# A change to a kernel

A Trainium2 kernel in raw Bass. Each change is traced through the code before it is run; then its result is given, and at the end why.

## The kernel

This version passes the check below. Parts that the changes do not touch are left out, as marked.

~~~python
from contextlib import ExitStack, contextmanager
import numpy as np
import concourse.bass as bass
from concourse import mybir
F32 = mybir.dt.float32
F32R = mybir.dt.float32r
I32 = mybir.dt.int32
ACT = mybir.ActivationFunctionType
ALU = mybir.AluOpType
AX = mybir.AxisListType
ds = bass.ds
P = 128
# ... lines 13 to 28 left out
BC = BH * BD
# ... lines 30 to 38 left out
    def __init__(self, engine, sem, start=0):
        self.engine, self.sem, self.start, self.n = engine, sem, start, 0
# ... lines 41 to 75 left out
def by_token(dram, n):
    return dram[ds(n, 1)].rearrange("a (t p) c -> p (a t) c", p=P)
def by_channel(dram, n):
    return dram[ds(n, 1)].rearrange("a p k t -> p (a k) t")
# ... lines 80 to 92 left out
def rest_of(nc, rest, x, high):
    return nc.vector.tensor_tensor(rest, x, high.bitcast(F32), ALU.subtract)
THREE = ((1, 0), (0, 0), (0, 1))
RING = 4
# ... lines 97 to 108 left out
def down_pe(nc, pe, s, slot, h, d, j, hidden, ps_d, hs_ready, down_done):
    pe.wait_ge(hs_ready, s + 3)
# ... lines 111 to 122 left out
def high_act(nc, act, s, slot, raw, h, h_ready, down_done, hh_ready):
    act.wait_ge(h_ready, s + 3)
    act.wait_ge(down_done, s + 1)
    nc.scalar.copy(h[0][:, slot, :], raw[:, slot % 2, :]).then_inc(hh_ready, 1)
def product_dve(nc, dve, s, slot, ps_u, gelu, raw, gelu_ready, hs_ready, h_ready):
    dve.wait_ge(gelu_ready, s + 1)
    dve.wait_ge(hs_ready, s + 1)
    nc.vector.tensor_tensor(raw[:, slot % 2, :], gelu[:, slot % 2, :], ps_u[slot % 2][:, :], ALU.mult).then_inc(h_ready, 1)
def rest_dve(nc, dve, s, slot, raw, h, hh_ready, hs_ready):
    dve.wait_ge(hh_ready, s + 1)
    rest_of(nc, h[1][:, slot, :], raw[:, slot % 2, :], h[0][:, slot, :]).then_inc(hs_ready, 1)
HB_E = I_E // P
# ... lines 135 to 141 left out
PIECES = 2 * KC + HB_E // RING
class Mixture:
    def __init__(self, nc, ctx, tag, rounds_before, scores, slot_token, slot_weight, row_sems):
# ... lines 145 to 150 left out
        self.ident = s.sb("ident", [P, P])
# ... lines 152 to 160 left out
        self.raw = s.sb("raw", [P, 2, T])
        self.h = [s.sb(f"h_{part}", [P, RING, T], F32R) for part in ("high", "rest")]
# ... lines 163 to 182 left out
        self.w_in = [s.sem(f"{m}_in") for m in "gud"]
# ... lines 184 to 198 left out
    def piece(self, q, m):
        which, n = (m // KC, m % KC) if m < 2 * KC else (2, m - 2 * KC)
# ... lines 201 to 203 left out
        i = slice(n * RING * C, (n + 1) * RING * C)
        return self.whole[2][:, 0, i], parts[0][:, q, 0, i], parts[1][:, q, 0, i]
def load_weights(sp, mix, e, m, dram):
    sp.dma_start(mix.whole[m][:, :, :].rearrange("p k i -> p (k i)"), dram[ds(e, 1)].rearrange("a p k i -> p (a k i)")).then_inc(mix.w_in[m], 16)
def high_weights_act(nc, act, mix, e, q, m):
    if m in (0, KC, 2 * KC):
        act.wait_ge(mix.w_in[m // KC], 16 * e + 16)
    w, high, _ = mix.piece(q, m)
    nc.scalar.copy(high, w).then_inc(mix.w_high, 1)
def rest_weights(ops, engine, mix, e, q, m):
    w, high, rest = mix.piece(q, m)
    engine.wait_ge(mix.w_high, PIECES * e + m + 1)
    ops.tensor_tensor(rest, w, high.bitcast(F32), ALU.subtract).then_inc(mix.w_split, 1)
def transpose_rows_pe(nc, pe, mix, i, q, e, k):
    if k == 0:
        pe.wait_ge(mix.gathered[q], mix.START_ROWS + DONE * i + DONE)
    pe.wait_ge(mix.x_split, KC * e + KC + k)
    for t in range(CT):
        last = nc.tensor.transpose(mix.ps_x[:, t * P:(t + 1) * P], mix.xg[:, q, t, k * P:(k + 1) * P], mix.ident[:, :])
    last.then_inc(mix.x_T, 1)
def high_rows_act(nc, act, mix, e, q, k):
    act.wait_ge(mix.x_T, KC * e + k + 1 + KC)
    nc.scalar.copy(mix.xs[0][:, q, k, :], mix.ps_x[:, :]).then_inc(mix.x_high, 1)
def rest_rows_dve(nc, dve, mix, e, q, k):
    dve.wait_ge(mix.x_high, KC * e + k + 1)
    rest_of(nc, mix.xs[1][:, q, k, :], mix.ps_x[:, :], mix.xs[0][:, q, k, :]).then_inc(mix.x_split, 1)
def slot_of(mix, k, r):
    return mix.partsT[:, k, :, :].rearrange("p t (b e) -> p (t b) e", e=E)[:, :, ds(r, 1)]
def hits_dve(nc, mix, ch, r):
    mine = mix.mine
    ch.link(nc.vector.tensor_tensor(mine[:, :, :, :].rearrange("p m a c -> p m (a c)"), slot_of(mix, 0, r).to_broadcast([P, NT * B, HITS]),
                                    mix.halves[:, :].unsqueeze(1).to_broadcast([P, NT * B, HITS]), ALU.is_equal))
    for k in range(3):
        part = mix.token[:, :].unsqueeze(2) if k == 0 else mix.weight[:, k - 1, :, ds(r, 1)]
        nc.vector.tensor_tensor(mix.value[:, :, :, k, :], mine[:, :, :, :], part.unsqueeze(3).to_broadcast([P, NT * B, 2, CT]),
                                ALU.mult).then_inc(mix.value_ready, 1)
def hot_dve(nc, mix, r, quarter):
    m = slice(M * quarter, M * quarter + M)
    nc.vector.tensor_tensor(mix.onehot[:, m, :], slot_of(mix, 1, r)[:, m, :].to_broadcast([P, M, LOW]),
                            mix.iota[:, 0:LOW].unsqueeze(1).to_broadcast([P, M, LOW]), ALU.is_equal).then_inc(mix.hot_ready, 1)
def find_pe(nc, pe, mix, r, quarter):
    if quarter == 0:
        pe.wait_ge(mix.value_ready, 3 * r + 3)
        if not (isinstance(r, int) and r == 0):
            pe.wait_ge(mix.list_ready, r)
    pe.wait_ge(mix.hot_ready, QUARTERS * r + quarter + 1)
    for m in range(M * quarter, M * quarter + M):
        last = nc.tensor.matmul(mix.ps_f, mix.value[:, m, :, :, :].rearrange("p a v c -> p (a v c)"), mix.onehot[:, m, :],
                                start=(m == 0), stop=(m == NT * B - 1))
    if quarter == QUARTERS - 1:
        last.then_inc(mix.found_ready, 1)
def take_dve(nc, dve, mix, r):
    dve.wait_ge(mix.found_ready, r + 1)
    nc.vector.tensor_copy(mix.found[:, :], mix.ps_f).then_inc(mix.found_taken, 1)
def place_slots_pe(nc, pe, mix, r):
    pe.wait_ge(mix.found_taken, r + 1)
    for a in range(2):
        last = nc.tensor.matmul(mix.ps_s[LOW * a:LOW * a + LOW, :, :].rearrange("p v c -> p (v c)"), mix.found[:, :],
                                mix.ident[0:COLS, 3 * CT * a:3 * CT * a + 3 * CT], start=True, stop=True)
    last.then_inc(mix.listed, 1)
def lists_dve(nc, dve, mix, ch, r):
    dve.wait_ge(mix.listed, r + 1)
    token, weight = [x[:, ds(r, 1), :].rearrange("p a c -> p (a c)") for x in (mix.slot_token, mix.slot_weight)]
    ch.link(nc.vector.tensor_copy(token, mix.ps_s[:, 0, :]))
    ch.link(nc.vector.tensor_copy(weight, mix.ps_s[:, 1, :]))
    nc.vector.tensor_tensor(weight, weight, mix.ps_s[:, 2, :], ALU.add).then_inc(mix.list_ready, 1)
def take_index_pool(nc, pool, mix, use, e, q):
    nc.gpsimd.tensor_copy(mix.index[use][:, q, :], mix.slot_token[:, ds(e, 1), :].rearrange("p a c -> p (a c)")).then_inc(mix.index_ready[use], 1)
    hold(pool, mix.index_ready[use], e + 1, mix.held)
def gather_pool(nc, pool, mix, rows_xn, q, t):
    nc.gpsimd.indirect_dma_start(mix.xg[:, q, t, :], None, rows_xn, bass.IndirectOffsetOnAxis(mix.index[0][:, q, t:t + 1], 0),
                                 bounds_check=B * T - 1).then_inc(mix.gathered[q], 16)
LISTS = 3
# ... lines 277 to 283 stand in the diff
    STEPS = HB * B
    assert HB == RING and SEARCH == 2 * RANK
    rows_xn = xn_d.rearrange("b t c -> (b t) c")
    with ExitStack() as ctx:
        s = Store(nc, ctx, tag)
        st, thr, ident, ps_c = mix.st, mix.thr, mix.ident, mix.ps_c
        assert KC * T == CT * C
        g, u = [[part[:, 1, :, 0:I_S] for part in parts] for parts in (mix.g, mix.u)]
        d = [part[:, 1, 0, 0:HB * C].rearrange("p (j c) -> p j c", c=C) for part in mix.d]
        gT, uT = [w[:, :, :].rearrange("p k i -> p (k i)")[:, 0:KC * I_S].rearrange("p (k i) -> p k i", k=KC) for w in mix.whole[0:2]]
        dT = mix.whole[2][:, 0, 0:HB * C].rearrange("p (j c) -> p j c", c=C)
        x, xs, gelu, raw, h = mix.eo, mix.xs, mix.gelu, mix.raw, mix.h
        ps_g, ps_u, ps_d = mix.ps_g, mix.ps_u, mix.ps_d
        xT = [mix.xg[:, p, :, :].rearrange("p t c -> p (t c)").rearrange("p (k x) -> p k x", k=KC) for p in range(2)]
        same = s.sb("same", [P, P])
        before = s.sb("before", [P, P])
        bits = s.sb("bits", [P, len(BITS)], I32)
        cand = s.sb("cand", [P, 1])
        got = s.sb("got", [P, 1])
        work = s.sb("work", [P, T])
        count = s.sb("count", [P, 1])
        need = s.sb("need", [P, 1])
        offset = s.sb("offset", [P, 1])
        search = (st, thr, bits, cand, got, work, count, ps_c)
        sel, pos = [mix.partsT[:, k, :, :].rearrange("p t r -> p (t r)") for k in range(2)]
        ones = mix.weight[:, 0, :, :].rearrange("p m e -> p (m e)")
        equal = mix.weight[:, 1, :, :].rearrange("p m e -> p (m e)")
        posi = mix.weight[:, :, :, :].rearrange("p k m e -> p k (m e)").bitcast(I32)
        parts = mix.partsT[:, :, :, :].rearrange("p k t r -> p k (t r)")
        table_in = s.sem("table_in")
        const_in = s.sem("const_in")
        st_ready = s.sem("st_ready")
        counted = s.sem("counted")
        summed = s.sem("summed")
        parts_ready = s.sem("parts_ready")
        parts_T = s.sem("parts_T")
        parts_taken = s.sem("parts_taken")
        own_in = [s.sem(f"own_in{m}") for m in range(3)]
        own_high = s.sem("own_high")
        own_split = s.sem("own_split")
        xT_in = [s.sem(f"xT_in{p}") for p in range(2)]
        x_in = [s.sem(f"x_in{p}") for p in range(2)]
        chain = s.sem("chain")
        t_high = s.sem("t_high")
        t_split = s.sem("t_split")
        gu_ready = s.sem("gu_ready")
        gelu_ready = s.sem("gelu_ready")
        h_ready = s.sem("h_ready")
        hh_ready = s.sem("hh_ready")
        hs_ready = s.sem("hs_ready")
        down_done = s.sem("down_done")
        d_taken = s.sem("d_taken")
        block = ctx.enter_context(s.programs())
        def own_piece(m):
            if m < 2 * KC:
                w, parts = ((gT, g), (uT, u))[m // KC]
                return w[:, m % KC, :], parts[0][:, m % KC, :], parts[1][:, m % KC, :]
            return [w[:, 2 * (m - 2 * KC):2 * (m - 2 * KC) + 2, :].rearrange("p j c -> p (j c)") for w in (dT, *d)]
        @block.sync
        def _(sp):
# ... lines 344 to 350 left out
            for tile, name in ((ident, "ident"), (same, "same"), (bits, "bits")):
                sp.dma_start(tile[:, :], const[name]).then_inc(table_in, 16)
# ... lines 353 to 356 left out
            for tile, name in ((before, "before"), (mix.iota, "iota"), (mix.token, "token")):
                sp.dma_start(tile[:, :], const[name]).then_inc(const_in, 16)
            for m in range(3):
                sp.wait_ge(own_split, (KC, 2 * KC, PIECES)[m])
# ... lines 361 to 372 left out
        def _(pe):
# ... lines 374 to 376 left out
            def turn_scores():
                pe.wait_ge(table_in, 16 * 3)
                for t in range(NT):
                    last = nc.tensor.transpose(mix.ps_x[:, t * P:(t + 1) * P], mix.scores[:, t, :, :].rearrange("p b e -> p (b e)"), ident[:, :])
                last.then_inc(st_ready, 1)
            def down(step, tiles):
# ... lines 383 to 385 left out
                pe.wait_ge(hs_ready, step + 3)
                return part_down_pe(nc, tiles, j, h, d, j, HB, ps_d)
            def places(step):
                r, at = (step - LISTS_AT) // 2, (step - LISTS_AT) % 2
                if step < RANK:
                    sum_pe(nc, pe, 2 * step + 1, same, count, ps_c, counted, summed)
                if step == RANK + 1:
                    sum_pe(nc, pe, SEARCH, same, count, ps_c, counted, summed)
                if step == RANK + 2:
                    pe.wait_ge(const_in, 16 * 3)
                    sum_pe(nc, pe, SEARCH + 1, before, count, ps_c, counted, summed)
                if step == RANK + 4:
                    sum_pe(nc, pe, SEARCH + 2, before, count, ps_c, counted, summed)
                if step == PARTS_AT:
                    pe.wait_ge(parts_ready, 1)
                    for k, ps in enumerate((mix.ps_x, mix.ps_r)):
                        for t in range(NT):
                            last = nc.tensor.transpose(ps[:, t * P:(t + 1) * P], parts[:, k, t * P:(t + 1) * P], ident[:, :])
# ... lines 404 to 407 left out
                    for quarter in range(QUARTERS):
                        find_pe(nc, pe, mix, r - 1, quarter)
                if 1 <= r <= LISTS and at == 1:
                    place_slots_pe(nc, pe, mix, r - 1)
            for step in range(STEPS):
                n, j = step // HB, step % HB
                if j == 0:
                    pe.wait_ge(t_split, KC * n + KC)
                xb = [part[:, n % 2, :, :] for part in xs]
                pe.wait_ge(h_ready, step + 1)
                half_hidden_pe(nc, xb, g, j, ps_g[j % 2])
                if step == 0:
                    turn_scores()
                    pe.wait_ge(own_split, 2 * KC)
                elif step < RANK:
                    sum_pe(nc, pe, 2 * step, same, count, ps_c, counted, summed)
                half_hidden_pe(nc, xb, u, j, ps_u[j % 2]).then_inc(gu_ready, 1)
                if step == 0:
                    sum_pe(nc, pe, 0, same, count, ps_c, counted, summed)
                if step == LAG:
                    pe.wait_ge(own_split, PIECES)
                if step >= LAG:
                    down(step - LAG, range(0, NT // 2))
                places(step)
                if step >= LAG:
                    down(step - LAG, range(NT // 2, NT)).then_inc(down_done, 1)
                if step >= ROWS_AT:
                    transpose_rows_pe(nc, pe, mix, 0, 0, 0, step - ROWS_AT)
            for step in range(STEPS - LAG, STEPS):
                down(step, range(NT)).then_inc(down_done, 1)
        @block.scalar
        def _(act):
            act.sem_inc(down_done, RING)
            def split_x(n):
                p = n % 2
                act.wait_ge(xT_in[p], 16 * (n // 2) + 16)
                for k in range(KC):
                    nc.scalar.copy(xs[0][:, p, k, :], xT[p][:, k, :]).then_inc(t_high, 1)
            def split_own(m):
                if m in (0, KC, 2 * KC):
                    act.wait_ge(own_in[m // KC], 16)
                w, high, _ = own_piece(m)
                nc.scalar.copy(high, w).then_inc(own_high, 1)
            for m in range(KC):
                split_own(m)
            split_x(0)
            for m in range(KC, PIECES):
                split_own(m)
            for step in range(STEPS):
                n, j = step // HB, step % HB
                gelu_act(nc, act, step, j, ps_g, gelu, gu_ready, h_ready, gelu_ready)
                if j == 0 and n + 1 < B:
                    split_x(n + 1)
                high_act(nc, act, step, j, raw, h, h_ready, down_done, hh_ready)
                if WEIGHTS_AT <= step < WEIGHTS_AT + PIECES:
                    high_weights_act(nc, act, mix, 0, 0, step - WEIGHTS_AT)
                if step >= ROWS_AT:
                    high_rows_act(nc, act, mix, 0, 0, step - ROWS_AT)
        @block.gpsimd
# ... lines 467 to 479 stand in the diff
                    if first % 2 == 0:
                        hold(pool, mix.list_ready, r + 1, mix.held)
                        take_index_pool(nc, pool, mix, 0, r, r)
                    for t in range(2 * (first % 2), 2 * (first % 2) + 2):
                        gather_pool(nc, pool, mix, rows_xn, r, t)
        @block.vector
        def _(dve):
            dve.sem_inc(h_ready, 2)
            dve.sem_inc(hs_ready, 2)
            ch = Chain(dve, chain)
            def split_own(m):
                w, high, rest = own_piece(m)
                dve.wait_ge(own_high, m + 1)
                rest_of(nc, rest, w, high).then_inc(own_split, 1)
            def total(of, op, scalar):
                nc.vector.tensor_scalar(work[:, :], of, scalar, None, op, op1=ALU.add, accum_out=count[:, :]).then_inc(counted, 1)
            def finish(n):
                p = n % 2
                dve.wait_ge(x_in[p], 16 * (n // 2) + 16)
                dve.wait_ge(down_done, RING + HB * n + HB)
                for t in range(NT):
                    nc.vector.tensor_tensor(x[:, p, t, :], x[:, p, t, :], ps_d[t // 2][:, t % 2, :], ALU.add).then_inc(d_taken, 1)
            def places(step):
                if step == RANK:
                    total(st[:, :], ALU.is_gt, thr[:, :])
                if step == RANK + 1:
                    dve.wait_ge(summed, SEARCH + 1)
                    ch.link(nc.vector.tensor_scalar(need[:, :], ps_c, -1.0, float(CAP), ALU.mult, ALU.add))
                    total(st[:, :], ALU.is_equal, thr[:, :])
                if step == RANK + 2:
                    dve.wait_ge(summed, SEARCH + 2)
                    ch.link(nc.vector.tensor_copy(offset[:, :], ps_c))
                    ch.link(nc.vector.tensor_scalar(equal, st[:, :], thr[:, :], None, ALU.is_equal))
                    ch.link(nc.vector.tensor_tensor_scan(pos, ones, equal, offset[:, :], ALU.mult, ALU.add))
                if step == RANK + 3:
                    ch.link(nc.vector.scalar_tensor_tensor(equal, pos, need[:, :], equal, ALU.is_le, ALU.mult))
                    ch.link(nc.vector.scalar_tensor_tensor(sel, st[:, :], thr[:, :], equal, ALU.is_gt, ALU.add))
                    total(sel, ALU.mult, 1.0)
                if step == RANK + 4:
                    dve.wait_ge(summed, SEARCH + 3)
                    ch.link(nc.vector.tensor_copy(offset[:, :], ps_c))
                    ch.link(nc.vector.tensor_tensor_scan(pos, ones, sel, offset[:, :], ALU.mult, ALU.add))
                    ch.link(nc.vector.tensor_tensor(pos, pos, sel, ALU.mult))
                    ch.link(nc.vector.tensor_scalar(pos, pos, -1.0, None, ALU.add))
                if step == RANK + 5:
                    ch.link(nc.vector.tensor_copy(posi[:, 0, :], pos))
                    ch.link(nc.vector.tensor_single_scalar(posi[:, 1, :], posi[:, 0, :], LOW - 1, ALU.bitwise_and))
                    ch.link(nc.vector.tensor_single_scalar(posi[:, 0, :], posi[:, 0, :], 6, ALU.arith_shift_right))
                    nc.vector.tensor_copy(parts, posi).then_inc(parts_ready, 1)
                if step == PARTS_AT:
                    dve.wait_ge(const_in, 16 * 3)
                    ch.mark(nc.vector.tensor_copy(mix.halves[:, :].rearrange("p (a c) -> p a c", a=2), mix.iota[:, 0:HITS].rearrange("p (c a) -> p a c", a=2)))
                    sc = mix.scores[:, :, :, :].rearrange("p t b e -> p (t b e)")
                    high, rest = [mix.weight[:, k, :, :].rearrange("p m e -> p (m e)") for k in range(2)]
                    ch.link(nc.vector.tensor_single_scalar(high.bitcast(I32), sc.bitcast(I32), HIGH_BITS, ALU.bitwise_and))
                    ch.link(nc.vector.tensor_tensor(rest, sc, high, ALU.subtract))
                if step == PARTS_AT + 1:
                    dve.wait_ge(parts_T, 1)
                    for k, ps in enumerate((mix.ps_x, mix.ps_r)):
                        nc.vector.tensor_copy(mix.partsT[:, k, :, :].rearrange("p t r -> p (t r)"), ps[:, :]).then_inc(parts_taken, 1)
                    dve.wait_ge(parts_taken, 2)
                r, at = (step - LISTS_AT) // 2, (step - LISTS_AT) % 2
                if step >= LISTS_AT and at == 0:
                    if 1 <= r <= LISTS:
                        take_dve(nc, dve, mix, r - 1)
                    if r < LISTS:
                        hits_dve(nc, mix, ch, r)
                        hot_dve(nc, mix, r, 0)
                if step >= LISTS_AT and at == 1:
                    if 1 <= r <= LISTS:
                        lists_dve(nc, dve, mix, ch, r - 1)
                    if r < LISTS:
                        for quarter in range(1, QUARTERS):
                            hot_dve(nc, mix, r, quarter)
            ch.mark(nc.vector.memset(thr[:, :], 0.0))
            ch.mark(nc.vector.memset(ones, 1.0))
            for m in range(KC):
                split_own(m)
            dve.wait_ge(t_high, KC)
            for k in range(KC):
                rest_of(nc, xs[1][:, 0, k, :], xT[0][:, k, :], xs[0][:, 0, k, :]).then_inc(t_split, 1)
            for m in range(KC, 2 * KC):
                split_own(m)
            dve.wait_ge(table_in, 16 * 3)
            ch.settle()
            ch.link(nc.vector.tensor_tensor(cand[:, :].bitcast(I32), thr[:, :].bitcast(I32), bits[:, 1:2], ALU.bitwise_or))
            dve.wait_ge(st_ready, 1)
            ch.link(nc.vector.tensor_copy(st[:, :], mix.ps_x[:, :]))
            total(st[:, :], ALU.is_ge, cand[:, :])
            for m in range(2 * KC, PIECES):
                split_own(m)
            for step in range(STEPS):
                n, j = step // HB, step % HB
                if step < RANK:
                    search_dve(nc, dve, ch, 2 * step, search, summed, counted)
# ... lines 575 to 585 stand in the diff
def expert_stage(nc, tag, mix, xn_d, gT_d, uT_d, dT_d, y_d):
    HB = HB_E
    AHEAD = 3
    UP = 2 * KC
    rows_xn = xn_d.rearrange("b t c -> (b t) c")
    rows_y = y_d.rearrange("b t c -> (b t) c")
    with ExitStack() as ctx:
        s = Store(nc, ctx, tag)
        ident, slot_weight = mix.ident, mix.slot_weight
        g, u, d, xg, xs, gelu, raw, h, eo = mix.g, mix.u, mix.d, mix.xg, mix.xs, mix.gelu, mix.raw, mix.h, mix.eo
        ps_x, ps_g, ps_u, ps_d = mix.ps_x, mix.ps_g, mix.ps_u, mix.ps_d
        w_in, w_high, w_split, x_T, x_high, x_split = mix.w_in, mix.w_high, mix.w_split, mix.x_T, mix.x_high, mix.x_split
        index_ready, held, gathered, added, y_out = mix.index_ready, mix.held, mix.gathered, mix.added, mix.y_out
        START_ROWS = mix.START_ROWS
        chain = s.sem("chain")
        gu_ready = s.sem("gu_ready")
        gelu_ready = s.sem("gelu_ready")
        h_ready = s.sem("h_ready")
        hh_ready = s.sem("hh_ready")
        hs_ready = s.sem("hs_ready")
        down_done = s.sem("down_done")
        d_taken = s.sem("d_taken")
        s.sems += mix.sems
        block = ctx.enter_context(s.programs())
        X_STEP = 4
        FOUND_STEP = 3
        TAKE_STEP = 7
        def pieces_at(j):
            return range(j, min(j + 1, PIECES))
        def every_expert(engine, expert):
            for e in range(2):
                expert(0, e)
            with engine.Fori(1, (E - AHEAD) // 2) as i:
                for q in range(2):
                    expert(i, q)
            for e in range((E - AHEAD) // 2 * 2, E):
                expert(e // 2, e % 2)
        def is_within(i, q, first, last):
            return not isinstance(i, int) or first <= 2 * i + q <= last
        @block.sync
        def _(sp):
            def next_loads(e):
                for m, last in enumerate((UP // 2, UP, PIECES)):
                    sp.wait_ge(w_split, PIECES * e + last)
                    load_weights(sp, mix, e + 1, m, (gT_d, uT_d, dT_d)[m])
            with nc.sync.Fori(0, E - 1) as e:
                next_loads(e)
        @block.gpsimd
        def _(pool):
            def gather(e, q):
                hold(pool, mix.list_ready, e + 1, held)
                take_index_pool(nc, pool, mix, 0, e, q)
                for t in range(CT):
                    gather_pool(nc, pool, mix, rows_xn, q, t)
            def step(i, q, more, first=False):
                e = 2 * i + q
                if more:
                    hold(pool, x_T, KC * e + 2 * KC, held)
                    gather(e + 2, q)
                if first and q == 0:
# ... lines 646 to 665 left out
        def _(pe):
            def down(e, q, j, step):
                if j == 0:
                    pe.wait_ge(w_split, PIECES * e + PIECES)
                    pe.wait_ge(d_taken, CT * e)
                by_block = [part[:, q, :, :].rearrange("p a (j c) -> p (a j) c", c=C) for part in d]
                down_pe(nc, pe, step, j % RING, h, by_block, j, HB, ps_d, hs_ready, down_done)
            def expert(i, q):
                e = 2 * i + q
                first, last = isinstance(e, int) and e == 0, isinstance(e, int) and e == E - 1
                pe.wait_ge(w_split, PIECES * e + UP)
# ... lines 677 to 694 left out
        def _(act):
            act.sem_inc(down_done, RING)
            def expert(i, q):
                e = 2 * i + q
                more = not (isinstance(e, int) and e == E - 1)
                for j in range(HB):
# ... lines 701 to 703 left out
                    for m in mine:
                        if m == UP:
                            act.wait_ge(down_done, RING + HB * e)
                        high_weights_act(nc, act, mix, e + 1, 1 - q, m)
                    high_act(nc, act, step, j % RING, raw, h, h_ready, down_done, hh_ready)
# ... lines 709 to 712 left out
        def _(dve):
            dve.sem_inc(h_ready, 2)
            dve.sem_inc(hs_ready, 2)
            def finish(e, q, i, early):
# ... lines 717 to 720 left out
                dve.wait_ge(down_done, RING + HB * e + HB)
# ... lines 722 to 725 left out
            def expert(i, q, early=False):
# ... lines 727 to 729 left out
                for j in range(HB):
                    step = HB * e + j
                    mine_at = pieces_at(j) if more else ()
                    product_dve(nc, dve, step, j, ps_u, gelu, raw, gelu_ready, hs_ready, h_ready)
                    for m in mine_at:
                        rest_weights(nc.vector, dve, mix, e + 1, 1 - q, m)
                    rest_dve(nc, dve, step, j % RING, raw, h, hh_ready, hs_ready)
# ... lines 737 to 784 left out
def window_stage(nc, tag, const, x_d, wqT_d, wkT_d, wvT_d, woT_d, gamma_d, bias_d, rows_in, y_d, post):
# ... lines 786 to 789 left out
    with ExitStack() as ctx:
# ... lines 791 to 794 left out
        ident = s.sb("ident", [P, P])
# ... lines 796 to 807 left out
        raw = s.sb("raw", [P, 2, BC])
# ... lines 809 to 817 left out
        w_whole = {"q": spare["q"].rearrange("p c t -> p (c t)").rearrange("p (k i) -> p k i", k=KC),
# ... lines 819 to 831 left out
        w_in = {kind: s.sem(f"w_in_{kind}") for kind in ("q", "k", "v")}
        ident_in = s.sem("ident_in")
# ... lines 834 to 901 left out
                return False
            return not isinstance(b, int) or 0 <= b < B
        def steps(order, b, t):
            for kind, k, off in order:
                at = tile_at(b, t, off)
                if exists(kind, *at):
                    yield kind, k, *at
        def rounds(engine, unit):
            for t in range(NT - 2, NT):
                unit(-1, t)
            for b in range(2):
                for t in range(NT):
                    unit(b, t)
            with engine.Fori(2, B - 1) as b:
                for t in range(NT):
                    unit(b, t)
            for t in range(NT):
                unit(B - 1, t)
            for t in range(2):
                unit(B, t)
        def number(b, t):
            return NT * b + t
        def reach(engine, sem, value):
            if not isinstance(value, int) or value > 0:
                engine.wait_ge(sem, value)
        def reach_alone(engine, sem, value):
            if not isinstance(value, int) or value > 0:
                hold(engine, sem, value, held)
        def qk_number(kind, k):
            return (2 if kind in ("k", "k_T") else 0) + k
        @block.sync
        def _(sp):
            def tokens(dram, b, t):
                return dram[ds(b, 1)].rearrange("a t c -> t (a c)")[t * P:(t + 1) * P, :]
            def load(b, t):
                w = number(b, t)
                reach_alone(sp, y_out[t], 16 * b)
                reach_alone(sp, yn_ready, w - NT + 1)
                sp.dma_start(x[:, t, :], tokens(x_d, b, t)).then_inc(x_in[t], 16)
            def store(b, t):
                w = number(b, t)
                reach_alone(sp, x_added, w + 1)
                sp.dma_start(tokens(y_d, b, t), x[:, t, :]).then_inc(y_out[t], 16)
            def store_normed(b, t):
                w = number(b, t)
                reach_alone(sp, yn_ready, w + 1)
                sp.dma_start(tokens(xn_d, b, t), yn[:, t, :]).then_inc(yn_out[t], 16)
            def store_turned(b, t):
                w = number(b, t)
                reach_alone(sp, ynT_copied, w + 1)
                sp.dma_start(by_channel(xnT_d, b)[:, :, t * P:(t + 1) * P], ynT[:, :, t * P:(t + 1) * P]).then_inc(ynT_out[t], 16)
            def unit(b, t):
                for kind, _, *at in steps(WINDOW_SYNC_ORDER, b, t):
                    if kind == "load":
                        if not isinstance(at[0], int) or at[0] > 0 or at[1] > 1:
                            load(*at)
                    elif kind == "store":
                        store(*at)
                    elif kind == "store_normed":
# ... lines 961 to 972 stand in the diff
            sp.dma_start(bias[:, :, :], bias_d).then_inc(bias_in, 16)
            sp.dma_start(gwT[:, :, :], gate_d).then_inc(gate_in, 16)
            rounds(nc.sync, unit)
            for t in range(NT):
                sp.wait_ge(y_out[t], 16 * B)
                sp.wait_ge(yn_out[t], 16 * B)
                sp.wait_ge(ynT_out[t], 16 * B)
        @block.tensor
        def _(pe):
            def bank_free(kind, k, b, t):
                w = number(b, t)
                if kind == "x":
                    pe.wait_ge(x_split, w + 1)
                elif kind in ("q", "k"):
                    pe.wait_ge(raw_taken, 4 * w + qk_number(kind, k) + 1)
                elif kind == "v":
                    pe.wait_ge(v_copied, 2 * w + k + 1)
                elif kind == "q_T":
                    pe.wait_ge(qT_copied, 2 * w + k + 1)
                elif kind == "k_T":
                    pe.wait_ge(kT_copied, 2 * w + k + 1)
                elif kind == "out":
                    pe.wait_ge(x_added, w + 1)
                elif kind == "xn_T":
                    pe.wait_ge(ynT_copied, w + 1)
                else:
                    pe.wait_ge(shifted, b + 1)
            def section(kind, k, b, t):
                w = number(b, t)
                if kind == "x":
                    pe.wait_ge(x_normed, w + 1)
                    for c in range(KC):
                        last = nc.tensor.transpose(ps_w[:, c * P:(c + 1) * P], xn[:, t % 2, c * P:(c + 1) * P], ident[:, :])
                    last.then_inc(filled["x"], 1)
                elif kind in ("q", "k", "v"):
                    pe.wait_ge(x_split, w + 1)
                    if isinstance(w, int) and w == 0 and k == 0:
                        pe.wait_ge(w_split, 1 + ("q", "k", "v").index(kind))
                    terms = [(c, x_part, w_part) for c in range(KC) for x_part, w_part in ((1, 0), (0, 0), (0, 1))]
                    for c, x_part, w_part in terms:
                        last = nc.tensor.matmul(ps_w[:, :], xs[x_part][:, t % 2, c, :], wT[kind][w_part][:, c, k * HW:(k + 1) * HW],
                                                start=((c, x_part, w_part) == terms[0]), stop=((c, x_part, w_part) == terms[-1]))
                    last.then_inc(filled["v" if kind == "v" else "qk"], 1)
                elif kind in ("q_T", "k_T"):
                    which = 0 if kind == "q_T" else 1
                    pe.wait_ge(normed_ready, 2 * w + which + 1)
                    for c in range(4):
                        last = nc.tensor.transpose(ps_w[:, c * P:(c + 1) * P], normed[:, which, (4 * k + c) * P:(4 * k + c + 1) * P], ident[:, :])
                    last.then_inc(filled["T"], 1)
                elif kind == "out":
                    pe.wait_ge(o_taken, 2 * w + 2)
                    if isinstance(w, int) and w == 0:
                        pe.wait_ge(wo_split, 1)
                    terms = [(c, o_part, w_part) for c in range(CH) for o_part, w_part in ((1, 0), (0, 0), (0, 1))]
                    for c, o_part, w_part in terms:
                        last = nc.tensor.matmul(ps_w[:, 0:C], oT[o_part][:, c, :], wo[w_part][:, c, :],
                                                start=((c, o_part, w_part) == terms[0]), stop=((c, o_part, w_part) == terms[-1]))
                    last.then_inc(filled["out"], 1)
                elif kind == "xn_T":
                    pe.wait_ge(yn_ready, w + 1)
                    for c in range(KC):
                        last = nc.tensor.transpose(ps_w[:, c * P:(c + 1) * P], yn[:, t, c * P:(c + 1) * P], ident[:, :])
# ... lines 1035 to 1055 left out
            def unit(b, t):
                for i, (kind, k, off) in enumerate(WINDOW_ORDER):
# ... lines 1058 to 1076 left out
                    elif kind == "probs_T":
                        pe.wait_ge(divided, 8 * w + k + 1)
                        reach(pe, copied, 8 * w + k - 1)
                        for r in range(2):
                            for c in range(lo, 2):
                                mm = nc.tensor.transpose(ps_p[k % 2][:, r, c, :], prob[:, 2 * (k % 4) + r, c * P:(c + 1) * P], ident[:, :])
# ... lines 1083 to 1094 left out
            pe.wait_ge(ident_in, 16)
            pe.wait_ge(gains_row, 1)
            for c in range(CH):
                turned = nc.tensor.transpose(ps_s[0][0][:, 0, c:c + 1], raw[0:1, 0, c * P:(c + 1) * P], ident[0:1, 0:1])
# ... lines 1099 to 1101 left out
        def _(act):
            def unit(b, t):
                for kind, k, *at in steps(WINDOW_SCALAR_ORDER, b, t):
# ... lines 1105 to 1109 left out
                    elif kind in ("q", "k"):
# ... lines 1111 to 1117 left out
                        nc.scalar.activation(square[:, :], raw[:, which, k * HW:(k + 1) * HW], ACT.Square, scale=BC ** -0.5, accum_out=ss[:, which, k:k + 1]).then_inc(squared, 1)
# ... lines 1119 to 1145 left out
            def split_weights(kind):
                act.wait_ge(w_in[kind], 16)
                for c in range(KC):
                    for half in (slice(0, HW), slice(HW, BC)):
                        nc.scalar.copy(wT[kind][0][:, c, half], w_whole[kind][:, c, half]).then_inc(w_high, 1)
# ... lines 1151 to 1162 left out
        def _(pool):
            nc.gpsimd.memset(minus_half[:, :], -0.5).then_inc(half_set, 1)
            pool.wait_ge(half_set, 1)
            def unit(b, t):
                for kind, k, *at in steps(WINDOW_POOL_ORDER, b, t):
# ... lines 1168 to 1176 left out
                    elif kind == "normed":
# ... lines 1178 to 1180 left out
                        nc.gpsimd.tensor_scalar(normed[:, k, :], raw[:, k, :], rrms[:, k:k + 1], 1.0, ALU.mult, ALU.mult).then_inc(normed_ready, 1)
# ... lines 1182 to 1192 left out
        def _(dve):
            def unit(b, t):
                for kind, k, *at in steps(WINDOW_VECTOR_ORDER, b, t):
# ... lines 1196 to 1206 left out
                    elif kind == "x_normed":
                        reach_alone(dve, x_rstd, w + 1)
                        reach_alone(dve, filled["x"], w - 1)
                        nc.vector.tensor_scalar(xn[:, p, :], x[:, at[1], :], mv[:, p, 0:1], rstd[:, p:p + 1], ALU.subtract, ALU.mult).then_inc(x_normed, 1)
# ... lines 1211 to 1216 left out
                    elif kind in ("q", "k"):
# ... lines 1218 to 1226 left out
                        nc.vector.tensor_copy(raw[:, which, k * HW:(k + 1) * HW], ps_w[:, :]).then_inc(raw_taken, 1)
# ... lines 1228 to 1270 left out
                    elif kind == "y_normed":
# ... lines 1272 to 1274 left out
                        nc.vector.tensor_scalar(yn[:, at[1], :], x[:, at[1], :], y_mv[:, p, 0:1], y_rstd[:, p:p + 1], ALU.subtract, ALU.mult).then_inc(yn_ready, 1)
                    elif kind == "gate":
# ... lines 1277 to 1280 left out
                        nc.vector.tensor_tensor(sm[:, :, :], logits, mx[:, :, :].to_broadcast([P, NT, E]), ALU.subtract).then_inc(shifted, 1)
# ... lines 1282 to 1289 left out
            def split_weights(kind):
                i = ("q", "k", "v").index(kind)
                for c in range(KC):
                    for j, half in enumerate((slice(0, HW), slice(HW, BC))):
                        dve.wait_ge(w_high, HALVES * KC * i + HALVES * c + j + 1)
                        rest = rest_of(nc, wT[kind][1][:, c, half], w_whole[kind][:, c, half], wT[kind][0][:, c, half])
# ... lines 1296 to 1302 left out
            def set_gains():
                dve.wait_ge(gamma_in, 16)
                nc.vector.tensor_tensor(raw[0:1, 0, :], raw[0:1, 0, :], raw[0:1, 1, :], ALU.mult).then_inc(gains_row, 1)
# ... lines 1306 to 1376 left out
        return sum(step[0] in kinds for step in relative_steps(b, g, RELATIVE_ORDER))
# ... lines 1378 to 1388 left out
        before = early + sum(count(n // NG, n % NG) for n in range(min(u, NG * B)))
# ... lines 1390 to 1392 left out
    before = early + sum(count(0, n) for n in range(NG)) - each + sum(count(1, n) for n in range(g))
# ... lines 1394 to 1400 left out
def relative_stage(nc, tag, const, x_d, wT_d, rows_d, table_d, base_d, bins_d, bins_base_d, vbase_d, scratch, proj_d, bias_d, gate_d, x1_d, xn_d, xnT_d, gates):
# ... lines 1402 to 1405 left out
    with ExitStack() as ctx:
        s = Store(nc, ctx, tag)
        ident = s.sb("ident", [P, P])
# ... lines 1409 to 1476 left out
        w_in = s.sem("w_in")
# ... lines 1478 to 1526 left out
        first_loads = ((ident, const["ident"]), (whole_table, table_d), (rows, rows_d), (whole_base, base_d))
        small_loads = ((upper, const["upper"]), (iota, const["iota"]), (number, const["token"]), (scale, const["row_scale"]),
# ... lines 1529 to 1564 left out
        def _(sp):
            sp.dma_start(xi[:, :, :], by_token(x_d, 0)).then_inc(xi_in, 16)
            for loads, sem in ((first_loads, const_in), (small_loads, small_in), (w_loads, w_in)):
                for tile, dram in loads:
                    sp.dma_start(tile[tuple(slice(None) for _ in tile.shape)], dram).then_inc(sem, 16)
# ... lines 1570 to 1640 left out
            for tile, dram in ((proj, proj_d), (bias, bias_d), (gwT, gate_d)):
                sp.dma_start(tile[tuple(slice(None) for _ in tile.shape)], dram).then_inc(late_in, 16)
# ... lines 1643 to 1695 left out
        def _(pe):
            pe.wait_ge(const_in, 16 * len(first_loads))
            pe.wait_ge(in_normed, 1)
            for c in range(KC):
                for t in range(NT):
                    last = nc.tensor.transpose(ps_s[0][:, c, t * P:(t + 1) * P], xi[:, t, c * P:(c + 1) * P], ident[:, :])
# ... lines 1702 to 1710 left out
            pe.wait_ge(w_in, 16 * len(w_loads))
            pe.wait_ge(set_up, 1)
            def fill(kind, b, g, k=0):
# ... lines 1714 to 1731 left out
                elif kind == "x_T":
                    pe.wait_ge(in_normed, b + 1)
                    for t in range(NT):
                        last = nc.tensor.transpose(ps_w[:, t * P:(t + 1) * P], xi[:, t, k * P:(k + 1) * P], ident[:, :])
                elif kind == "o_T":
                    wait_copied(pe, b, NG - 1, "out", range(1))
                    for t in range(NT):
                        last = nc.tensor.transpose(ps_w[:, t * P:(t + 1) * P], o[:, t, k * P:(k + 1) * P], ident[:, :])
# ... lines 1740 to 1746 left out
                elif kind == "y_T":
                    pe.wait_ge(yn_ready, b + 2)
                    for t in range(NT):
                        last = nc.tensor.transpose(ps_w[:, t * P:(t + 1) * P], yn[:, t, k * P:(k + 1) * P], ident[:, :])
# ... lines 1751 to 1760 left out
            def turn(kind, k, b, g):
# ... lines 1762 to 1766 left out
                if kind == "probs_T":
                    t, h = k // HG, k % HG
                    pe.wait_ge(exped, HG * tile_number(b, g, t) + h + 1)
                    for c in range(NT):
                        last = nc.tensor.transpose(bank[:, c * P:(c + 1) * P], prob[:, t % 2, h, 32 + c * P:32 + (c + 1) * P], ident[:, :])
                elif kind == "band":
                    pe.wait_ge(emptied, section(b, g, "s_neg") + 1)
                    for m in range(2):
                        t = 2 * k + m
                        for i in range(2):
                            by_head = bank[:, m * 2 * P:(m + 1) * 2 * P].rearrange("p (h x) -> p h x", h=HG)[:, :, 32 * i:32 * i + 32]
                            last = nc.tensor.transpose(by_head, summed[:, i, t * P:(t + 1) * P], ident[:, :])
                elif kind == "bins_T":
                    for t in range(2):
                        pe.wait_ge(bins_in[t], 16 * (2 * u + k + 1))
                    for m in range(4):
                        t, r = 2 * k + m % 2, m // 2
                        last = nc.tensor.transpose(bank[:, m * P:(m + 1) * P], bins[:, g % 2, t, 2 * r:2 * r + 2, :].rearrange("p h x -> p (h x)"), ident[:, :])
                else:
                    pe.wait_ge(emptied, section(b, g, "bins") + 1)
                    for t in range(NT):
                        last = nc.tensor.transpose(bank[:, t * P:(t + 1) * P], oT[:, t * P:(t + 1) * P], ident[:, :])
# ... lines 1789 to 2003 left out
        def _(dve):
# ... lines 2005 to 2017 left out
            def normed(end, to, rows, b, ready):
                hold(dve, rstd_ready[end], b + 1, held)
                for t in range(NT):
                    last = nc.vector.tensor_scalar(to[:, t, :], rows[:, t, :], mv[end][:, t, 0:1], rstd[end][:, t, :], ALU.subtract, ALU.mult)
# ... lines 2022 to 2053 left out
            for d in range(2):
                ch.mark(nc.vector.tensor_tensor(base[:, d].rearrange("p g h x -> p (g h x)"), table[:, d].rearrange("p g h x -> p (g h x)"),
                                                base[:, d].rearrange("p g h x -> p (g h x)"), ALU.subtract))
            for i in range(4):
                ch.mark(nc.vector.reduce_sum(at[:, i:i + 1], ident[:, :].rearrange("p (h r) -> p r h", r=32)[:, AD + i, :], AX.X))
            dve.wait_ge(small_in, 16 * len(small_loads))
            ch.mark(nc.vector.tensor_copy(residue_i[:, :], number[:, 0:1]))
            ch.mark(nc.vector.tensor_tensor(bins_w[:, :, :, :], bins_w[:, :, :, :], bins_b, ALU.subtract))
            for h in range(HG):
                ch.mark(nc.vector.tensor_tensor(v_step[:, :, h, 0:AD], vbase[:, 0, :].rearrange("p (g h d) -> p g h d", g=NG, h=HG)[:, :, h, :],
                                                vbase[:, 1, :].rearrange("p (g h d) -> p g h d", g=NG, h=HG)[:, :, h, :], ALU.subtract))
# ... lines 2065 to 2089 left out
            dve.wait_ge(w_in, 16 * len(w_loads))
# ... lines 2091 to 2106 left out
            def empty(kind, b, g, ch, k=0):
# ... lines 2108 to 2113 left out
                elif kind == "logits":
# ... lines 2115 to 2118 left out
                    last = nc.vector.tensor_tensor(sm[:, :, :], logits, mx[:, :, :].to_broadcast([P, NT, E]), ALU.subtract)
# ... lines 2120 to 2210 left out
def hybrid_block(nc, ins, out):
    def scratch(name, shape):
        return nc.dram_tensor(name, shape, F32, kind="Internal").ap()
    with ExitStack() as ctx:
        scores = ctx.enter_context(nc.sbuf_tensor("scores", [P, NT, B, E], F32))
        slot_token = ctx.enter_context(nc.sbuf_tensor("slot_token", [P, E, CT], I32))
        slot_weight = ctx.enter_context(nc.sbuf_tensor("slot_weight", [P, E, CT], F32))
# ... lines 2218 to 2236 left out
def constants():
# ... lines 2238 to 2264 left out
    return {
        "ident": np.eye(P, dtype=f),
# ... lines 2267 to 2343 left out
~~~

## The check

Each version is built for the chip and then run in the instruction-level simulator with its race detector on. The run must end, and the outputs must be finite and agree with the reference within bounds. A version can fail by a data race, a semaphore race, a deadlock, NaN or inf, wrong values, a read of memory that it has not written, or a refusal by the build. The simulator fills memory that was never written with NaN and refuses most reads of bytes that still belong to an earlier tile. The race detector takes semaphore waits and drains, with what follows from them, as order. Queue order serves between TensorE's matmuls and transposes, except in the row-tile case below; on another engine it does not order a compute instruction's write after an earlier compute instruction's read, whatever the distance. It also counts as data races, when nothing orders them, two engines on one PSUM bank and 32-partition quadrant, reads included; two matmuls from different row tiles of one tiling mode into one bank and quadrant; and two Pool instructions in which different Q7 cores both read or both write the same 16 partitions, the cores being counted from each operand's start partition. A wait on an engine's compute instruction covers its earlier compute instructions. Most reads of SBUF or PSUM bytes last written under another tensor's name are refused, padding included.

## Change 1, to the kernel above

~~~diff
--- before.py
+++ after.py
@@ -277,7 +277,8 @@
 RANK = SEARCH // 2
 PARTS_AT = RANK + 6
 LISTS_AT = RANK + 8
-WEIGHTS_AT = RANK + 1
+WEIGHTS_AT = RANK - 2 * RING
+RESTS_AT = RANK + 1
 ROWS_AT = HB_S * B - KC
 def shared_stage(nc, tag, const, mix, xnT_d, x_d, xn_d, own, experts, y_d):
     HB = HB_S
@@ -467,13 +468,16 @@
         def _(pool):
             for step in range(STEPS):
                 n, j = step // HB, step % HB
-                pool.wait_ge(hh_ready, step + 1)
-                nc.gpsimd.tensor_tensor(h[1][:, j, :], raw[:, j % 2, :], h[0][:, j, :].bitcast(F32), ALU.subtract).then_inc(hs_ready, 1)
+                if step < RESTS_AT:
+                    pool.wait_ge(hh_ready, step + 1)
+                    nc.gpsimd.tensor_tensor(h[1][:, j, :], raw[:, j % 2, :], h[0][:, j, :].bitcast(F32), ALU.subtract).then_inc(hs_ready, 1)
                 if j == 0 and n + 1 < B:
                     pool.wait_ge(t_high, KC * (n + 1) + KC)
                     for k in range(KC):
                         nc.gpsimd.tensor_tensor(xs[1][:, 1 - n % 2, k, :], xT[1 - n % 2][:, k, :], xs[0][:, 1 - n % 2, k, :].bitcast(F32),
                                                 ALU.subtract).then_inc(t_split, 1)
+                if WEIGHTS_AT <= step < WEIGHTS_AT + PIECES:
+                    rest_weights(nc.gpsimd, pool, mix, 0, 0, step - WEIGHTS_AT)
                 first = step - LISTS_AT - 3
                 if 0 <= first < 4:
                     r = first // 2
@@ -575,11 +579,11 @@
                 product_dve(nc, dve, step, j, ps_u, gelu, raw, gelu_ready, hs_ready, h_ready)
                 if step < RANK:
                     search_dve(nc, dve, ch, 2 * step + 1, search, summed, counted)
+                if step >= RESTS_AT:
+                    rest_dve(nc, dve, step, j, raw, h, hh_ready, hs_ready)
                 if j == LAG - 1 and n > 0:
                     finish(n - 1)
                 places(step)
-                if WEIGHTS_AT <= step < WEIGHTS_AT + PIECES:
-                    rest_weights(nc.vector, dve, mix, 0, 0, step - WEIGHTS_AT)
                 if step >= ROWS_AT:
                     rest_rows_dve(nc, dve, mix, 0, 0, step - ROWS_AT)
             finish(B - 1)
@@ -961,12 +965,13 @@
                         store_normed(*at)
                     else:
                         store_turned(*at)
+            sp.dma_start(ident[:, :], const["ident"]).then_inc(ident_in, 16)
             sp.dma_start(w_whole["q"], wqT_d).then_inc(w_in["q"], 16)
             for sem, value in rows_in:
                 sp.wait_ge(sem, value)
             load(0, 0)
             sp.dma_start(raw[0:1, :, :], gamma_d[0:1, :, :]).then_inc(gamma_in, 16)
-            for tile, dram, sem in ((ident, const["ident"], ident_in), (w_whole["k"], wkT_d, w_in["k"]), (w_whole["v"], wvT_d, w_in["v"])):
+            for tile, dram, sem in ((w_whole["k"], wkT_d, w_in["k"]), (w_whole["v"], wvT_d, w_in["v"])):
                 sp.dma_start(tile[tuple(slice(None) for _ in tile.shape)], dram).then_inc(sem, 16)
             load(0, 1)
             sp.dma_start(woT.rearrange("p a b -> p (a b)").rearrange("p (k c) -> p k c", k=CH), woT_d).then_inc(wo_in, 16)
~~~

### Trace

1. Hunks in order.
 - Constants: `WEIGHTS_AT` becomes `RANK - 2 * RING`, and `RESTS_AT = RANK + 1` is new.
 - Pool loop of the shared stage: the `h[1]` rest runs only for `step < RESTS_AT` (buffers `h`, `raw`; semaphores `hh_ready`, `hs_ready`). `rest_weights(nc.gpsimd, ...)` is added (buffers `mix.whole`, `mix.g/u/d` half 0; semaphores `w_high`, `w_split`).
 - DVE loop: `rest_dve` is added for `step >= RESTS_AT`; its `rest_weights` is removed.
 - Window stage, sync queue: the `ident` load, with `ident_in`, moves ahead of the `rows_in` waits.

2. Sizes. `assert HB == RING` gives HB = 4. `own_piece` takes blocks of the shared `d` in pairs, so there are two d pieces, and `PIECES = 2 * KC + 2`. SEARCH is not printed, so RANK stays a symbol, with RANK = 15 as an illustration (RESTS_AT = 16, WEIGHTS_AT = 7). RANK must be at least 8 for every piece to be emitted. The last search-related steps reach RANK + 15, and nothing printed suggests a small RANK.

3. Do the earlier weight splits clash with the shared stage's own weights? `piece(0, m)` writes half 0 of `g`, `u` and `d`. The shared operands are `part[:, 1, ...]`, half 1. The source `mix.whole` is reloaded after `sp.wait_ge(own_split, (KC, 2 * KC, PIECES)[m])`. ACT waits `mix.w_in[m // KC], 16` at m = 0, KC and 2*KC before reading. All own splits are issued by DVE before step 0 of its loop. The exact place of the expert-0 loads is in left-out lines. On the printed lines this closes.

4. Is the Pool `rest_weights` legal and ordered? Its three operands are SBUF tiles starting at the same partition, so the Trainium skill's PSUM prohibition for GpSimd (PSUM page) is not touched. `engine.wait_ge(mix.w_high, PIECES * e + m + 1)` with e = 0 covers the ACT write and, through ACT's wait, the load. ACT issues `high_weights_act` after `high_act` of the same step. Pool waits for the piece after its rest of that step. No cycle arises.

5. Can `w_split` be met by mixed increments? Pool makes 1..PIECES; DVE makes the later ones in the expert stage. The Pool pieces at steps RANK-8 onward precede Pool's later `t_split` increments in its program. PE waits `t_split` up to `KC * (B - 1) + KC`, and DVE's `finish(B - 1)` waits on PE's final `down_done`. A wait on an engine's compute instruction covers its earlier compute instructions, provided the last `t_split` batch comes after the last piece. For RANK = 15 that batch is at step 4(B-2), at least 24 with B of 8 or more, against a last piece near 12. This closes for that size.

6. `hs_ready` now has two sources. DVE seeds `dve.sem_inc(hs_ready, 2)`. Pool adds one for each step 0..RANK, and DVE adds one for each step from RANK+1. Value after Pool's rest of step s is s + 3. First trip: Pool rest(0) gives 3, met by `down(0)`, which waits `step + 3` = 3. Middle trip, step 7: value 10, Pool only. Both are sound.

7. The handover, with RANK = 15: must Pool rest(15) finish before DVE rest(16) increments? DVE at step 16 issues `product_dve`, waiting `hs_ready, s + 1` = 17. That value is 2 + 15, so rests 0..14 are done; rest(15) is not required. `search_dve` is skipped since step ≥ RANK. Then `rest_dve` waits `hh_ready, 17`, which comes from ACT's high(16).

8. Does high(16) imply Pool rest(15)? `high_act` waits `h_ready, 19`, meaning product(16), which step 7 showed needs only rest(14). It waits `down_done, 17`: seed 4 plus 13 downs, so down(12), which waited `hs_ready` 15, meaning rest(12). ACT's gelu(16) needs `gu_ready` from PE step 16. PE there waits `h_ready, 17`, meaning product(14), and has issued downs up to 15 - LAG. Those need `hs_ready` of at most 18 - LAG, so 17 or less for LAG ≥ 1.

9. Other Pool-to-DVE paths: `t_split` for batch 4 is incremented in Pool step 12, before rest(15), so it does not cover it. `split_x` at step 16 waits `xT_in`; its load lines are left out, but a buffer-reuse wait there would concern the split of batch 3, at Pool step 8. `places(15)` on DVE issues `total` without a wait on Pool. `finish` waits on `x_in` and on past downs. The Pool weight pieces end at step 12 if KC = 2 and are consumed in a later stage. `index_ready` and the gathers come after LISTS_AT. No path orders Pool rest(15) before DVE rest(16).

10. Consequence: both instructions can be in flight together. Pool rest(15) needs `hh_ready` 16, DVE rest(16) needs 17, on different engines. The waits for 18 are `down(15)` on PE and product(17) on DVE. They can be met by 15 Pool increments plus DVE's first one, or by 16 Pool increments. If DVE's comes first, PE reads `h[1][:, 3, :]` before Pool writes it, and product(17) overwrites `raw[:, 1, :]` while Pool still reads it. The same algebra holds for any RANK: the product of RANK+1 needs only rest(RANK-1).

11. Is the existing `t_split` sharing of the same kind? DVE makes the first KC increments. Pool's start after `t_high` 2*KC, which ACT gives after gelu(0), after `gu_ready`, after PE waited `t_split` KC. There the first source is fully ordered before the second; the `hs_ready` handover has no such link.

12. Deadlock by `rest_dve` before `finish`? rest(s) needs high(s), which needs down(s-4), and PE reaches that in an earlier step if LAG ≤ 3. `down(s - LAG)` needs an earlier rest. No cycle appears.

13. The window `ident` load: `pe.wait_ge(ident_in, 16)` still guards the reader, and the count is unchanged. Its bytes belong to a new tensor, now written before the `rows_in` waits. Whether an earlier stage's store still reads those bytes is decided by left-out stage and allocation lines. It stays possible, not shown.

14. Weighing: the `hs_ready` handover is shown by printed lines and exists on every schedule as an unordered pair of increments before one wait. The possible data damage on `h[1]` and `raw` follows from it, and the `ident` overlap is only possible. The forecast is a semaphore race on `hs_ready` at the step after RANK.

Verdict before the run: it fails with a semaphore race (chance of passing: 9 in 100).

### Result

The version failed with a semaphore race.

~~~text
SemaphoreRace: DVE (I-19825) increments semaphore 211:fs_hs_ready from 18 to 19 and is not ordered after PE (I-18574)'s wait for it >= 18, which can be met by Pool (I-19444) (incremented it to 18) and also by this update: on hardware the wait may pass after either.
~~~

## Trying a fix

Step 10 of the trace found this. With `RANK` 15, Pool's rest of step 15 makes 18 on `fs_hs_ready`; DVE's `rest_dve` at step `RESTS_AT` makes 19, unordered against PE's `down(15)` wait for 18. DVE has to wait for Pool's last increment before its first.

~~~diff
--- before.py
+++ after.py
@@ -580,4 +580,6 @@
                 if step < RANK:
                     search_dve(nc, dve, ch, 2 * step + 1, search, summed, counted)
+                if step == RESTS_AT:
+                    dve.wait_ge(hs_ready, step + 2)
                 if step >= RESTS_AT:
                     rest_dve(nc, dve, step, j, raw, h, hh_ready, hs_ready)
~~~

At step 16 the new wait asks for 18: the seed of 2 and Pool's 16 rests. DVE's increment to 19 then follows every increment that the wait for 18 counts. Pool's rest of step 15 needs `hh_ready` 16 and nothing from DVE's rest of step 16, so no cycle shows. The handover of `w_split` to DVE is ordered through `t_split` and `down_done`. The main risk is a hidden fault in the earlier window `ident` load, whose bytes rest on left-out lines. Chance of passing: 82 in 100.

The patched version passed the check.

The run confirms that the wait closes the race and that no second fault stops the check; the patched version was not run on a chip. The patch cures the fault and gives up only the overlap of Pool's rest of step 15 with DVE's rest of step 16 and what DVE issues after it. The order that the try claims for `w_split` rests on the values of `KC` and `B`, which are not printed. The cause's "before its first" is inexact: `dve.sem_inc(hs_ready, 2)` comes first. The early `ident` load passed, but no run tested it alone.

## Why change 1 failed

A wait for a count that the second engine's increment could meet in place of the first engine's needs that increment ordered after the wait or after the increments it counted. Before change 1 Pool made every rest of `h` in the shared stage, so after the seed `hs_ready` had one source.

The Trainium skill's architecture page says engines synchronize only through semaphores. A chip's PE could read `h[1][:, 3, :]` before Pool writes it, though no run shows this.

The trace in hindsight. The forecast was right, and steps 7 to 10 decided it. The illustration RANK = 15 agrees with the message.

Steps 3 and 13 rested on left-out load and allocation lines. Step 5's "near 12" assumed KC = 2, and steps 8 and 11 inferred the wait on `gu_ready` from the arguments of `gelu_act`, whose body is left out. The patched version keeps the early `ident` load and the Pool `rest_weights`, and it passed, so those doubts are settled for the check.

To carry over. When the increments of one counting semaphore move from one engine to another partway through a loop, check each wait that the new engine's first increment after the move could meet in place of the old engine's last one: that increment must be ordered after the wait or after the old engine's increments that the wait counts. A wait that needs only an earlier count does not supply that order.
